# A change to a kernel

A Trainium2 kernel in raw Bass. Each change is traced through the code before it is run; then its result is given, and at the end why.

## The inputs

The reference program's inputs, by name, type and shape:

~~~text
L0_attn_a_x: float32 [4, 1024, 256]
L0_attn_a_w_qkv: float32 [256, 768]
L0_attn_a_w_out: float32 [256, 256]
L0_attn_a_ln_scale: float32 [16]
L0_attn_a_ln_bias: float32 [16]
L0_attn_b_delta: float32 [256, 16, 1]
L0_attn_b_alpha: float32 [256, 16, 1]
L0_attn_b_beta: float32 [256, 16, 1]
L0_attn_b_gamma: float32 [256, 16]
L0_ffn_gate_w: float32 [16, 256]
L0_ffn_w1: float32 [16, 352, 256]
L0_ffn_w2: float32 [16, 256, 176]
L0_ffn_shared_w1: float32 [704, 256]
L0_ffn_shared_w2: float32 [256, 352]
~~~

## The kernel

This version passes the check below. Parts that the changes do not touch are left out, as marked.

~~~python
from contextlib import ExitStack
import numpy as np
import concourse.bass as bass
from concourse import mybir
F32 = mybir.dt.float32
F32R = mybir.dt.float32r
BF16 = mybir.dt.bfloat16
ACT = mybir.ActivationFunctionType
ALU = mybir.AluOpType
AX = mybir.AxisListType
P = 128
B, N, E = 4, 1024, 256
H, D = 16, 16
KE = E // P
NT = N // P
G = 4
# ... lines 17 to 21 left out
EPS = 1e-5
ONE = 1
NX, TOPK, IH, SH = 16, 6, 176, 352
# ... lines 25 to 34 left out
def attention(nc, x, w_qkv, w_out, ln_affine, rope, ident_in, x1):
    ctx = ExitStack()
    with ctx:
        def sb(name, shape, dt=F32):
            return ctx.enter_context(nc.sbuf_tensor(name, shape, dt))
# ... lines 40 to 50 left out
        neg_half = sb("neg_half", [P, G])
# ... lines 52 to 58 left out
        mv = sb("mv", [P, NT, 2])
        rstd = sb("rstd", [P, NT])
        pad = sb("pad", [P, 1])
        eps = sb("eps", [P, G])
# ... lines 63 to 124 left out
        S = lambda n: psum[:, 2 * (n % 2):2 * (n % 2) + 2, :]
# ... lines 126 to 136 left out
        ITEMS = 2 * QUAD
        TOTAL = NU * ITEMS
        def item(n):
# ... lines 140 to 167 left out
        ORDER = sorted(((unit, *k) for unit in range(-1, NU + 1) for k in turns(unit)),
                       key=lambda k: ITEMS * k[0] + turns(k[0])[k[1:]])
# ... lines 170 to 178 left out
        FIRST, END = -ITEMS - 4, TOTAL + 30
        DMAS = 2 * 3 * 2
        def place_first(engine, j):
            high = sq[:, 2 * j:2 * j + 2, :].rearrange("p c n -> p (c n)")
            low = cs[:, 2 * j:2 * j + 2, :].rearrange("p c n -> p (c n)")
            for c in range(4):
                for part, rows in enumerate(((high, high, low), (high, low, high))[j]):
                    for half in range(2):
                        engine.dma_start((qt, kt)[j][64 * half + D * part:64 * half + D * part + D, 0, c, :].bitcast(F32),
                                         rows[64 * half + D * c:64 * half + D * c + D, :]).then_inc(s_first[c // 2], 16)
        block = ctx.enter_context(nc.Block())
        @block.sync
        def _(sp):
# ... lines 192 to 211 left out
            def place(w, j):
# ... lines 213 to 223 left out
                for part, of in enumerate(((0, 0, 1), (0, 1, 0))[j]):
                    for half in range(2):
                        sp.dma_start(to[64 * half + D * part:64 * half + D * part + D, w % 2].bitcast(F32),
                                     by_head[w % 2, j, of, 64 * half:64 * half + 64, :].rearrange("(c d) n -> d c n", d=D)).then_inc(s_qk, 16)
# ... lines 228 to 254 left out
        def _(pool):
            pool.memset(v[:], 1.0).then_inc(s_made, 1)
            pool.memset(neg_half[:], -0.5).then_inc(s_made, 1)
            pool.memset(eps[:], EPS).then_inc(s_made, 1)
            pool.memset(head_eps[:], EPS).then_inc(s_made, 1)
            pool.wait_ge(s_made, 4)
            def token_rstd(b, g):
# ... lines 262 to 264 left out
                pool.tensor_tensor(r, mv[:, G * g:G * g + G, 1], eps[:], ALU.add).then_inc(s_eps, 1)
                pool.wait_ge(s_eps, n + 1)
                pool.tensor_tensor(r, r, neg_half[:, 0:G], ALU.pow).then_inc(s_rstd, 1)
            def causal(n):
# ... lines 269 to 271 left out
                if pool_squares(n):
                    pool.wait_ge(s_q1, n + 1)
                    pool.tensor_tensor(d, d, d, ALU.mult).then_inc(s_ad1, 1)
# ... lines 275 to 290 left out
        def _(act):
# ... lines 292 to 335 left out
            def deviation(unit):
                n = TURN[unit, "V", 0]
                act.wait_ge(s_t, n + 1)
                act.activation(rec, T(n)[:, 0:P], ACT.Sqrt, bias=head_eps[:]).then_inc(s_ta, 1)
            def high(unit, c):
                act.wait_ge(s_td, N_TD[TURN[unit, "R", c] + 1])
                act.activation(sq[:, c, :].bitcast(F32R), cs[:, c, :], ACT.Identity, bias=affine[:, 1:2]).then_inc(s_hi, 1)
# ... lines 343 to 379 left out
        def _(dve):
# ... lines 381 to 390 left out
            def normalise(b, i):
                if i % G == 0:
                    dve.wait_ge(s_rstd, NG * b + i // G + 1)
                dve.tensor_scalar(xa[:, i, :], xa[:, i, :], mv[:, i, 0:1], rstd[:, i:i + 1],
                                  ALU.subtract, ALU.mult).then_inc(s_xn, 1)
            def square(n):
# ... lines 397 to 400 left out
                dve.tensor_tensor(t, t, t, ALU.mult).then_inc(s_a, 1)
            def norm(m):
# ... lines 403 to 412 left out
                dve.tensor_tensor(to, o[:, :, :, 0:D], r.unsqueeze(3).to_broadcast([P, G, Q, D]),
                                  ALU.mult).then_inc(s_nrm, 1)
            def low_rows(unit, i):
                dve.wait_ge(s_xh, 4 * (unit // 2 + 1) + i + 1)
                dve.tensor_tensor(xl[:, i // 2, i % 2, :], T(TURN[unit, "XT", i]), xh[:, i // 2, i % 2, :].bitcast(F32),
                                  ALU.subtract).then_inc(s_td, 1)
            def low_out(unit, i):
                dve.wait_ge(s_aT, 4 * (unit // 2 - 1) + i + 1)
                dve.tensor_tensor(at_l[:, i % 2, :], T(TURN[unit, "AO", i]), at_h[:, i % 2, :].bitcast(F32),
                                  ALU.subtract).then_inc(s_td, 1)
            def rotate(unit, c):
# ... lines 424 to 436 left out
                dve.tensor_tensor(t[:, 1, :], bank, sines[:, GT * g:GT * g + GT], ALU.mult).then_inc(s_td, 1)
# ... lines 438 to 440 left out
            def standard(unit, c):
                n = TURN[unit, "R", c]
                dve.wait_ge(s_t, n + 1)
                dve.tensor_tensor(cs[:, c, :], cs[:, c, :], T(n), ALU.mult).then_inc(s_td, 1)
            def low(unit, c):
                dve.wait_ge(s_hi, 4 * (unit + 1) + c + 1)
                dve.scalar_tensor_tensor(out=cs[:, c, :].bitcast(F32R), in0=cs[:, c, :], scalar=affine[:, 1:2],
                                         in1=sq[:, c, :], op0=ALU.add, op1=ALU.subtract).then_inc(s_lo, 1)
            def residual(unit, y):
# ... lines 450 to 453 left out
                dve.tensor_tensor(t, t, T(TURN[unit, "Y", y]).rearrange("p (t e) -> p t e", e=E), ALU.add).then_inc(s_td, 1)
# ... lines 455 to 467 left out
            dve.tensor_tensor(wq_l[:, :, 2 * E:], wq_f[:, :, 2 * E:], wq_h[:, :, 2 * E:].bitcast(F32), ALU.subtract).then_inc(s_wl, 1)
            for i in range(G, NT):
                normalise(0, i)
            for n in range(FIRST, END):
# ... lines 472 to 502 left out
                if n == 20 - ITEMS:
                    dve.wait_ge(s_wh, 6)
                    dve.tensor_tensor(wo_l[:], wo_f, wo_h[:].bitcast(F32), ALU.subtract).then_inc(s_wl, 1)
        @block.tensor
        def _(pe):
# ... lines 508 to 586 left out
            def scores(n):
                unit, ql, u, pair = item(n)
                if unit == 0 and n % QUAD == 0:
                    pe.wait_ge(s_first[ql], 16 * 2 * 3 * 2 * 2)
                elif n % ITEMS == 0:
# ... lines 592 to 595 left out
                for j, col, tiles in BLOCKS[u][1]:
                    w = len(tiles) * P
                    for half in range(2):
                        lo = 64 * half
                        last = pe.matmul(S(n)[:, half, col:col + w], kt[lo:lo + 3 * D, unit % 2, c, j * P:(j + 1) * P],
                                         qt[lo:lo + 3 * D, unit % 2, c, tiles[0] * P:tiles[0] * P + w], start=True, stop=True)
                last.then_inc(s_s, 1)
            def values(n):
                unit, ql, u, _ = item(n)
# ... lines 605 to 652 left out
                    if kind == "AO":
                        transpose_out(unit, i)
                    if kind == "Y":
                        if unit == 2 and i == 0:
                            pe.wait_ge(s_wl, 2)
                        project_out(unit, i)
                    if kind == "V":
                        variance(unit)
NEVER = (-2.0 ** 98, -2.0 ** 99, -2.0 ** 100)
def ffn_schedule(groups, blocks, gate_first, put_off):
# ... lines 663 to 676 stand in the diff
    def parts(job):
        if job[0] == "places":
            return (0.6, 0.3, 0.45, 0.5)
        if job[0] == "weights":
            return (0.45,) + (0.55, 0.3) * len(groups[job[1]])
        return COST[job[0]]
    def add(ready, rank, *job):
        jobs.append((ready, rank, len(jobs) + len(pos), job))
    def allowed(job):
        kind = job[0]
        if kind == "stat":
            if job[1] == 1 and not all(p in shared_at and landed.get(group[p], 1e9) <= t for p in holder(job[2])):
                return False
            return sum(k[0] == "norm" and pos[k] < n for k in pos) > len(order) - 4
        if kind == "places":
            return job[1] == 0 or ("weights", job[1] - 1) in pos
        return True
    def free(q):
        return all(landed.get(group[p], 1e9) <= t and shared_at.get(p, 1e9) < n - 1 for p in holder(q))
    def holder(q):
        return [p for p in (*range(4), *range(NT, q + NT)) if p % 5 == (q + NT) % 5][-1:]
    def hindered():
        return any(j[3][:2] == ("stat", 1) and j[0] <= t + 2 and any(p not in shared_at for p in holder(j[3][2])) for j in jobs)
    def urgency(entry):
        _, rank, number, job = entry
        if job[:2] == ("stat", 0) and job[2] > len(start):
            rank = 1.5
        return rank, number
    def finished(job):
# ... lines 706 to 712 stand in the diff
        elif kind == "norm" and key[0] == 1:
            add(t + 2, 2, "lag", key[1])
        elif kind == "lag":
            at_act.setdefault(n + 1, []).append(("silu", key[0]))
            add(t + 2.5, 2, "conv", key[0])
        elif kind == "conv":
            add(t, 2, "stat", 2, key[0])
        elif kind == "choose":
            g = group[key[0]]
            if key[0] == groups[g][-1]:
                at_pe.setdefault(n + 1, []).append(("ranks", g))
                add(t + 2, 1, "places", g)
        elif kind == "places":
            g = key[0]
            units.extend((dve_t + 0.5, "scatter", q, b) for q in groups[g] for b in range(B))
            at_pe.setdefault(n + 1, []).append(("experts", g))
            add(t + 2, 1, "table", g)
            add(t, 1, "shift", g)
        elif kind == "shift":
            at_act.setdefault(n + 1, []).append(("exp", key[0]))
            add(t + 3, 1, "weights", key[0])
# ... lines 734 to 740 stand in the diff
        if split < SPLITS:
            need.append(1e9)
        if before >= 0:
            need.append(pos.get(("norm", 2, before), 1e9) if before < NT else
                        pos.get(("more", before) if before in put_off else ("rows", before, B - 1), 1e9) + 5)
        if q >= 2:
            need.append(pos.get(("conv", q - 2) if q - 2 < NT else ("rows", q - 2, B - 1), 1e9))
        if q >= NT:
            need.append(pos.get(("conv", q - NT), 1e9) + 5)
        if q not in put_off:
            need.append(shared_at.get(q, 1e9) + 7)
        return max(need) + 1
    sums_at = {}
    waiting = []
    while True:
        item = None
        if n >= 0:
            q = len(start)
            if items and items[-1][0] == "S" and items[-1][2:] != (B - 1, 1):
                _, q0, b0, h0 = items[-1]
                item = ("S", q0, b0, 1) if h0 == 0 else ("S", q0, b0 + 1, 0)
            elif items and items[-1][0] == "L" and items[-1][2] != B - 1:
                item = ("L", items[-1][1], items[-1][2] + 1)
            elif q < TT and pos.get(("norm", 0, q) if q < NT else ("norm", 2, q - NT), 1e9) + 4 <= n:
                start[q] = n
                item = ("L", q, 0) if q in gate_first else ("S", q, 0, 0)
                if q in gate_first and q not in put_off:
                    soon.append(("S", q, 0, 0))
            elif soon and (q <= NT or not (left and landed.get(left[0][1], 1e9) + 3 <= t) or hindered()):
                item = soon.pop(0)
            elif left and landed.get(left[0][1], 1e9) + 3 <= t:
                item = left.pop(0)
                if not left or left[0][1] != item[1]:
                    last_r[item[1]] = n
            elif not left and len(start) == TT and late:
                item = late.pop(0)
        if n >= 0 and item is None and (left or len(start) < TT):
            t += 0.25
        else:
            if item is not None:
# ... lines 781 to 787 stand in the diff
            for g in [g for g in last_r if last_r[g] + 6 == n]:
                gathers.extend((t, "gather", q, b) for q in groups[g] for b in range(B))
            for q in [q for q in close_at if close_at[q] + 1 == n and (q % 1 == 0) and (items[close_at[q]][2] == B - 1)]:
                add(t, 1, "choose", q)
                del close_at[q]
            if norms and norms[0][0] <= t and (norms[0][1][1] != 1 or free(norms[0][1][2])) and not at_act.get(n):
                job = norms.pop(0)[1]
                at_act[n], at_act[n + 1] = [(*job, 0)], [(*job, 1)]
                n += 1
                finished(job)
                n -= 1
            dve_t = max(dve_t, t + 0.4)
            if item is not None and item[0] != "L":
                dve_t += 0.44 + (0.08 if item[0] == "S" and item[3] == 0 else 0)
            if split < SPLITS and (n in (FIRST + 2, FIRST + 3) or n > 0 and n % 4 == 2):
                dve_t += 0.38
                split += 1
            while dve_t < t + 1.8:
                if running is None:
                    for r in [r for r in waiting if r[0] <= dve_t][:1]:
# ... lines 808 to 814 left out
                        waiting.remove(r)
                        add(dve_t, 3, "rows", q, b)
                    able = [j for j in jobs if j[0] <= dve_t and allowed(j[3])]
                    if not able:
                        break
                    pick = min(able, key=urgency)
                    jobs.remove(pick)
                    running = [pick[3], 0]
                    if pick[3][0] == "stat":
                        order.append(pick[3])
                job, i = running
                at_dve.setdefault(n, []).append((*job, i))
                dve_t += parts(job)[i]
                running[1] += 1
                if running[1] == len(parts(job)):
                    running = None
                    finished(job)
# ... lines 832 to 838 stand in the diff
            t = max(t, dve_t - 2.45)
# ... lines 840 to 851 stand in the diff
                pool_t += 4.3
                if (q, b) == (groups[group[q]][-1], B - 1):
                    landed[group[q]] = pool_t + 2
                continue
            ok = gathers and gathers[0][0] <= pool_t and all(landed.get(g, 1e9) <= pool_t for g in alias)
            if ok:
                _, what, q, b = gathers[0]
                j = B * q + b - 4
                ok = j < 0 or pos.get(("rows", j // B, j % B), 1e9) < n
            if ok:
                gathers.pop(0)
                pool.append((what, q, b))
                pool_t += 4.3
                waiting.append((pool_t + 1.7, q, b))
                continue
            pool_t += 0.1
    return items, start, at_dve, at_act, at_pe, pool, {k[1:]: i for i, k in enumerate(order)}, pos, sums_at, FIRST, n + 6
def feed_forward(nc, x1, w1, w2, gate, taps_in, ident_in, weights_t, x3, out):
    ctx = ExitStack()
    with ctx:
        def sb(name, shape, dt=F32):
            return ctx.enter_context(nc.sbuf_tensor(name, shape, dt))
# ... lines 874 to 876 left out
        U32, I32 = mybir.dt.uint32, mybir.dt.int32
# ... lines 878 to 880 left out
        TT = 2 * NT
        GROUPS = [range(0, 2), range(2, 5), range(5, 8), range(8, 11), range(11, 14), range(14, 16)]
        GROUP = {q: g for g, tiles in enumerate(GROUPS) for q in tiles}
        NBK = [(TOPK * B * P * len(tiles) + NX * (P - 1)) // P for tiles in GROUPS]
        WE = 2 * IH
        PUT_OFF = range(TT - 4, TT)
        GATE_FIRST = (*GROUPS[0], *range(NT, TT))
        items, START, at_dve, at_act, at_pe, POOL, ROOT, POS, SUMS_AT, FIRST, END = ffn_schedule(GROUPS, NBK, GATE_FIRST, PUT_OFF)
# ... lines 889 to 893 left out
        late = lambda n: items[n][0] == "S" and items[n][1] in PUT_OFF
# ... lines 895 to 903 left out
        S_LAST = {q: items.index(("S", q, B - 1, 1)) for q in range(TT)}
        by_time = lambda table: {n: [k for k in table if table[k] == n] for n in set(table.values())}
# ... lines 906 to 909 left out
        before = sb("before", [P, P], F32R)
# ... lines 911 to 915 left out
        ysh = sb("ysh_sb", [P, 2, B, E])
        NXI, NY = 5, 4
        xin = sb("xin", [P, NXI, E])
        xt = sb("xt", [P, 3, E])
        sg = sb("sg", [P, 2, IH])
        ac = sb("ac", [P, 2, 240])
        ah = sb("ah", [P, 2, E], F32R)
        al = sb("al", [P, 2, E], F32R)
        yo = sb("yo", [P, NY, E])
# ... lines 925 to 934 stand in the diff
        rest = sb("rest", [P, B, NX + 2])
        top = sb("top", [P, B, 8])
        MB = 3 * B
        lg = sb("lg", [P, 2, MB, NX + 2])
        mx = sb("mx", [P, MB])
        mask = sb("mask", [P, 2, MB, NX], F32R)
        comb = sb("comb", [P, MB, NX])
        slot = sb("slot", [P, MB, NX])
        slots = sb("slots", [P, MB, 8])
        idx = sb("idx", [P, 3, MB, 8], U32)
# ... lines 945 to 949 left out
        ex = sb("ex", [P, 1])
        block_no = sb("block_no", [P, 1])
        table = sb("table", [1, 3, P], I32)
# ... lines 953 to 960 left out
        xn = lambda q: rows[:, 4 * (q - 4):4 * (q - 4) + 4] if 4 <= q < NT else xn5[:, q % 5]
# ... lines 962 to 965 left out
            if e == NX:
                return ws[:, k * (WE + NX):(k + 1) * (WE + NX)]
            return w[:, min(e, NX), k * WE:(k + 1) * WE]
        def w2_of(e):
            return wd[:, e]
        GU = lambda n: psum[:, n % 2, :]
        XT = psum[:, 2, 0:E]
        AT = lambda n: psum[:, 4 + n % 2, 0:E]
        Y = lambda m: psum[:, 6 + m % 2, 0:E]
# ... lines 975 to 982 stand in the diff
        s_w1 = sem("f_w1")
        s_acc = [sem(f"f_acc{i}") for i in range(3)]
        s_ysh = [sem(f"f_ysh{i}") for i in range(2)]
        s_out = [sem(f"f_out{i}") for i in range(3)]
        s_xi = [sem(f"f_xi{i}") for i in range(NXI)]
        s_ys = [sem(f"f_ys{i}") for i in range(NY)]
        s_rows = [sem(f"f_rows{i}") for i in range(4)]
        s_sc = [sem(f"f_sc{g}") for g in range(len(GROUPS))]
        SCATTERED = [16 * TOPK * B * len(tiles) for tiles in GROUPS]
# ... lines 992 to 1000 left out
        LOADS = [sum(1 for r in ((0, P), (P, IH), (P, IH)) for _ in pieces(e * IH + r[0], e * IH + r[1])) for e in EXPERTS]
        LANDED = [16 * sum(LOADS[i % 4:i + 1:4]) for i in range(len(EXPERTS))]
        W1_LOADS = [sum(1 for _ in pieces(e * IH, e * IH + IH)) for e in EXPERTS]
        block = ctx.enter_context(nc.Block())
        @block.sync
        def _(sp):
            tile_rows = lambda dram, q: dram[:, q % NT, :, :].rearrange("b p e -> p b e")
            def load_rows(q):
                if q >= 3:
                    sp.wait_ge(s["xn"], q - 2)
# ... lines 1011 to 1021 left out
            def down_rows(i):
                e, to = EXPERTS[i], stage(i)
                if i >= 4:
                    sp.wait_ge(s["wl"], 2 * (i - 3))
# ... lines 1026 to 1034 left out
            def block_rows(n):
                _, g, i = items[n]
# ... lines 1037 to 1042 left out
            def block_out(n):
                m = OIX[n]
                sp.wait_ge(s["y"], m + 1)
                if is_r(n):
                    _, g, i = items[n]
                    if i == 0 and g >= 3:
                        sp.wait_ge(s["sum1"], B * (GROUPS[g - 3][-1] + 1))
                    to = ys[g % 3][i * P:i * P + P, :]
                else:
                    _, q, b, _ = items[n]
                    to = shared[q // NT, b, q % NT]
                sp.dma_start(to, yo[:, m % NY]).then_inc(s_ys[m % NY], 16)
            def summands(q):
                use = NT + q
                before_ = q - 3
                if before_ < 0:
                    sp.wait_ge(s["xn"], use - 2)
                else:
                    if before_ < NT:
                        sp.wait_ge(s["xn"], NT + before_ + 1)
# ... lines 1063 to 1070 left out
                if 2 <= q < NT + 2:
                    sp.wait_ge(s["sum3"], q - 1)
                sp.wait_ge(s["wl"], 2 * len(EXPERTS))
                if q >= 2:
                    sp.wait_ge(s["sum1"], B * (q - 1))
                sp.dma_start(ysh[:, q % 2], tile_rows(shared[q // NT], q)).then_inc(s_ysh[q % 2], 16)
            def rows_out(q):
                if q < NT:
                    sp.wait_ge(s["sum3"], q + 1)
                elif q in PUT_OFF:
                    sp.wait_ge(s["more"], q + 1 - PUT_OFF[0])
                else:
                    sp.wait_ge(s["sum1"], B * q + B)
                sp.dma_start(tile_rows(x3 if q < NT else out, q), acc[:, (NT + q) % 3]).then_inc(s_out[(NT + q) % 3], 16)
            load_rows(0)
            sp.dma_start(ident[:], ident_in).then_inc(s["const"], 16)
            sp.dma_start(taps_raw, taps_in).then_inc(s["taps_in"], 16)
            for k in range(KE):
# ... lines 1089 to 1095 stand in the diff
            sp.wait_ge(s["taps_d"], 1)
            sp.wait_ge(s["taps_a"], 3)
            load_rows(2)
            early = 2
            SUMS = by_time(SUMS_AT)
            OUTS = by_time({q: POS["conv", q] + 3 if q < NT else POS[("more", q) if q in PUT_OFF else ("rows", q, B - 1)] + 3 for q in range(TT)})
            LOADS_AT = by_time({q: POS["norm", 0, q - 3] + 1 for q in range(3, NT)})
            for n in range(FIRST, END):
                for i in ([early] if n % 4 == 1 and early < len(EXPERTS) else []):
                    gate_up_rows(i)
                    down_rows(i)
                    early += 1
                for q in LOADS_AT.get(n, ()):
                    load_rows(q)
                if 0 <= n + 4 < NI and is_r(n + 4):
                    block_rows(n + 4)
                if 0 <= n - 5 < NI and closes(n - 5) and not late(n - 5):
                    block_out(n - 5)
                for q in OUTS.get(n, ()):
                    rows_out(q)
                for q in SUMS.get(n, ()):
                    summands(q)
            for i in range(3):
# ... lines 1119 to 1153 stand in the diff
                if spaces[0] > 1:
                    pool.wait_ge(s["space"], spaces[0] - 1)
                pool.tensor_tensor(spaced[:], ident[:], ident[:], ALU.add).then_inc(s["space"], 1)
            def scatter(q, b):
                g = GROUP[q]
                if b == 0 and q == GROUPS[g][0]:
                    pool.wait_ge(s["idx"], g + 1)
                    if g >= 3:
                        pool.wait_ge(s["t"], XIX(LAST[g - 3]) + 1)
                for k in range(TOPK):
                    at = idx[:, g % 3, local(q, b), k:k + 1]
                    pool.indirect_dma_start(xs[g % 3][0:NBK[g] * P, :], bass.IndirectOffsetOnAxis(at, 0), xn(q)[:, b, :],
                                            None).then_inc(s_sc[g], 16)
                    space()
            def gather(q, b):
                g, j = GROUP[q], B * q + b
                if b == 0 and q == GROUPS[g][0]:
                    stored(pool, LAST[g])
                    if g == 0:
                        for i in (1, 2):
                            pool.wait_ge(s_sc[i], SCATTERED[i])
                if j >= 4:
                    pool.wait_ge(s["sum1"], j - 3)
                for k in range(TOPK):
                    at = idx[:, g % 3, local(q, b), k:k + 1]
                    pool.indirect_dma_start(rowset(q, b)[:, k, :], None, ys[g % 3][0:NBK[g] * P, :],
# ... lines 1180 to 1188 stand in the diff
        @block.scalar
        def _(act):
            def high(n):
                i = XIX(n)
                act.wait_ge(s["t"], i + 1)
                if i >= 3:
                    act.wait_ge(s["g"], USERS[i - 3] + 1)
                act.activation(xt[:, i % 3], XT, ACT.Copy).then_inc(s["x"], 1)
            def silu(n):
# ... lines 1198 to 1201 left out
                act.activation(sg[:, f % 2], GU(n)[:, 0:IH], ACT.Silu).then_inc(s["sg"], 1)
            def high_act(n):
# ... lines 1204 to 1207 left out
                act.activation(ah[:, f % 2], AT(f), ACT.Copy).then_inc(s["ah"], 1)
            def output(n):
                m = OIX[n]
                act.wait_ge(s["d"], FIX[n] + 1)
                if late(n):
                    _, q, b, _ = items[n]
                    if q - 2 in PUT_OFF:
                        act.wait_ge(s["more"], q - 1 - PUT_OFF[0])
                    else:
                        act.wait_ge(s["sum1"], B * (q - 1))
# ... lines 1218 to 1222 left out
            def exp(g):
                act.wait_ge(s["sm"], g + 1)
                t = lg[:, g % 2, 0:B * len(GROUPS[g]), 0:NX]
                act.activation(t, t, ACT.Exp).then_inc(s["ex"], 1)
                act.activation(warm[:, 0:1], warm[:, 0:1], ACT.Silu)
            def conv_silu(q):
                act.wait_ge(s["conv"], q + 1)
                z = ysh[:, q % 2]
                act.activation(z, z, ACT.Silu).then_inc(s["silu"], 1)
            def norm(which, q, part):
                k, of = ROOT[which, q], acc[:, (q if which == 0 else NT + q) % 3]
                to = xn(q if which == 0 else NT + q)
                if part == 0:
                    act.wait_ge(s["root"], k + 1)
                    if which == 1:
# ... lines 1238 to 1240 left out
                for b in (2 * part, 2 * part + 1):
                    last = act.activation(to[:, b], of[:, b], ACT.Identity, scale=rstd[:, k % 4, b:b + 1], bias=bias[:, k % 4, b:b + 1])
                    last.then_inc(s["norm"], 1)
                if part and which != 1:
                    act.wait_ge(s["norm"], B * k + B)
                    act.activation(warm[:, 1:2], warm[:, 1:2], ACT.Copy).then_inc(s["xn"], 1)
            def split(i):
                act.wait_ge(s_stage[i % 4], LANDED[i])
                to = w2_of(EXPERTS[i])
                act.activation(to[:, 0:E], stage(i)[:, 0], ACT.Copy).then_inc(s["wh"], 1)
# ... lines 1251 to 1257 stand in the diff
                act.wait_ge(s["taps_p"], r + 1)
                act.activation(taps[:, 2 * r:2 * r + 2], psum[:, r, :].rearrange("p (m e) -> p m e", e=E), ACT.Copy).then_inc(s["taps_a"], 1)
            act.activation(warm[:, 0:1], warm[:, 0:1], ACT.Silu)
            done = 0
            for n in range(FIRST, END):
                if 0 <= n < NI and full(n):
                    silu(n)
                if 0 <= n + 2 < NI and own_x(n + 2):
                    high(n + 2)
                if n in (FIRST + 1, FIRST + 2) or (n > 0 and n % 4 == 1 and done < len(EXPERTS)):
                    split(done)
                    done += 1
# ... lines 1270 to 1273 left out
                for what, *key in at_act.get(n, ()):
                    if what == "exp":
                        exp(*key)
                    elif what == "norm":
                        norm(*key)
                    else:
                        conv_silu(*key)
        @block.vector
        def _(dve):
            links = [0]
            def link(ins):
                links[0] += 1
                ins.then_inc(s["link"], 1)
                dve.wait_ge(s["link"], links[0])
            def link_apart(ins):
                link(ins)
                dve.memset(pad[:], 0.0)
            def tap_columns():
                sd, sa, be, ga = (tw[:, i] for i in range(4))
                dve.wait_ge(s["taps_a"], 1)
                link(dve.tensor_tensor(sa, sd, sa, ALU.mult))
                link(dve.tensor_tensor(be, be, ga, ALU.mult))
                link(dve.tensor_tensor(be, be, sa, ALU.mult))
                link(dve.tensor_scalar(be, be, float(1.0 / 16) ** 0.5, None, ALU.mult))
                link(dve.tensor_scalar(sa, sa, -1.0, 1.0, ALU.mult, ALU.add))
                for m in range(LAGS):
                    link(dve.reduce_sum(kcol[:, m], be, AX.X))
                    if m < LAGS - 1:
                        link(dve.tensor_tensor(be, be, sa, ALU.mult))
                zd = diag.rearrange("p (m k n) -> p m k n", m=LAGS, k=KE)
                for m in range(LAGS):
                    for k in range(KE):
                        last = dve.tensor_scalar(zd[:, m, k], ident[:], kcol[:, m, k:k + 1], None, ALU.mult)
                last.then_inc(s["taps_d"], 1)
            def split(i):
                to = w2_of(EXPERTS[i])
                dve.wait_ge(s["wh"], 2 * i + 2)
                dve.tensor_tensor(to[:, E:2 * E], stage(i)[:, 0], to[:, 0:E].bitcast(F32), ALU.subtract).then_inc(s["wl"], 1)
                rem = to[64:P, 2 * E:3 * E]
                dve.tensor_tensor(rem, stage(i)[64:P, 1], rem.bitcast(F32), ALU.subtract).then_inc(s["wl"], 1)
            def summed(which, q):
                return acc[:, (q if which == 0 else NT + q) % 3]
            def stat(which, q, part):
                k, of = ROOT[which, q], summed(which, q)
                if part == 0:
                    if k >= 4:
                        dve.wait_ge(s["norm"], B * (k - 3))
                    if which == 0:
                        dve.wait_ge(s_acc[q % 3], 16 * (q // 3 + 1))
                    else:
                        dve.wait_ge(s["sum1" if which == 1 else "sum3"], B * q + B if which == 1 else q + 1)
                if part < 2:
                    for b in (2 * part, 2 * part + 1):
# ... lines 1327 to 1336 stand in the diff
                if full(n):
                    dve.wait_ge(s["sg"], FIX[n] + 1)
                if gates(n):
                    q, b = items[n][1:3]
                    dve.tensor_copy(lg[:, GROUP[q] % 2, local(q, b), 0:NX], u[:, WE:WE + NX]).then_inc(s["lgc"], 1)
                if full(n):
                    f = FIX[n]
                    if f >= 2:
                        dve.wait_ge(s["a"], f - 1)
                    t, to = sg[:, f % 2], ac[:, f % 2]
                    dve.tensor_tensor(to[:, IH:240], t[:, 112:IH], u[:, IH + 112:2 * IH], ALU.mult)
                    dve.tensor_tensor(to[:, 0:IH], t, u[:, IH:2 * IH], ALU.mult).then_inc(s["m"], 1)
            def low_act(n):
                f = FIX[n]
                dve.wait_ge(s["ah"], f + 1)
                dve.tensor_tensor(al[:, f % 2], AT(f), ah[:, f % 2].bitcast(F32), ALU.subtract).then_inc(s["al"], 1)
            def choose(q, part):
                g, lo = GROUP[q], local(q, 0)
                t = lg[:, g % 2, lo:lo + B]
                if part == 0:
                    dve.wait_ge(s["lgc"], B * q + B)
                    for b in range(B):
                        last = dve.max(top[:, b], t[:, b, 0:NX])
                    link(last)
                    link_apart(dve.tensor_copy(top[:, :, TOPK:8], t[:, :, NX:NX + 2]))
                else:
                    for b in range(B):
                        last = dve.match_replace(rest[:, b], top[:, b], t[:, b], NEVER[2])
                    link(last)
                    if g >= 2 and q == GROUPS[g][0]:
                        dve.wait_ge(s["rank"], g - 1)
                    dve.tensor_scalar(mask[:, g % 2, lo:lo + B], rest[:, :, 0:NX], NEVER[2], None, ALU.is_equal).then_inc(s["mask"], 1)
            def places(g, part):
                nb = B * len(GROUPS[g])
                to = slot[:, 0:nb]
                if part == 0:
                    dve.wait_ge(s["rank"], g + 1)
                    link(dve.tensor_scalar(base[:], COUNT, 1.0 / P, (P / 2 - 0.5) / P, ALU.mult, ALU.add))
                    dve.tensor_scalar(nbk[:], base[:], ROUND, ROUND, ALU.add, ALU.subtract)
                    link(dve.tensor_scalar(cnt[:, 0, 8:], base[:], ROUND, ROUND, ALU.add, ALU.subtract))
                    for i, step in enumerate((1, 2, 4, 8)):
                        of, to_ = cnt[:, i % 2], cnt[:, 1 - i % 2]
                        link(dve.tensor_tensor(to_[:, 8:], of[:, 8:], of[:, 8 - step:8 + NX - step], ALU.add))
                    ends = cnt[:, 0, 8:]
                    dve.tensor_scalar(le[:], ends, block_no[:], None, ALU.is_le)
                    link(dve.tensor_tensor(base[:], ends, nbk[:], ALU.subtract))
                    dve.reduce_sum(ex[:], le[:], AX.X)
                    link(dve.tensor_scalar(base[:], base[:], float(P), 1.0, ALU.mult, ALU.add))
                    dve.tensor_scalar(ex[:], ex[:], float(NX - 1), None, ALU.min)
                elif part == 1:
                    link(dve.tensor_tensor(to, RANK(nb).rearrange("p (b e) -> p b e", e=NX),
                                           base[:].unsqueeze(1).to_broadcast([P, nb, NX]), ALU.add))
                    link_apart(dve.tensor_tensor(to, to, mask[:, g % 2, 0:nb].bitcast(F32), ALU.mult))
                elif part == 2:
                    for b in range(nb // 2):
                        dve.max(slots[:, b], slot[:, b])
                else:
                    for b in range(nb // 2, nb):
                        last = dve.max(slots[:, b], slot[:, b])
                    link(last)
                    dve.tensor_scalar(idx[:, g % 3, 0:nb], slots[:, 0:nb], -1.0, None, ALU.add).then_inc(s["idx"], 1)
            def shift(g, part):
                nb = B * len(GROUPS[g])
                t = lg[:, g % 2, 0:nb, 0:NX]
                link(dve.reduce_max(mx[:, 0:nb], t, AX.X))
                dve.tensor_tensor(t, t, mx[:, 0:nb].unsqueeze(2).to_broadcast([P, nb, NX]), ALU.subtract).then_inc(s["sm"], 1)
            def weights(g, part):
                nb = B * len(GROUPS[g])
                if part == 0:
                    t, m = lg[:, g % 2, 0:nb, 0:NX], mx[:, 0:nb]
                    dve.wait_ge(s["ex"], g + 1)
                    link(dve.reduce_sum(m, t, AX.X))
                    link(dve.reciprocal(m, m))
                    link(dve.tensor_tensor(comb[:, 0:nb], t, m.unsqueeze(2).to_broadcast([P, nb, NX]), ALU.mult))
                    link(dve.tensor_tensor(comb[:, 0:nb], comb[:, 0:nb], mask[:, g % 2, 0:nb].bitcast(F32), ALU.mult))
# ... lines 1412 to 1414 left out
                if part % 2:
                    link(dve.tensor_tensor(pick, slot[:, lo:lo + B].unsqueeze(2).to_broadcast(shape),
                                           slots[:, lo:lo + B, 0:TOPK].unsqueeze(3).to_broadcast(shape), ALU.is_equal))
                    link(dve.tensor_tensor(pick, pick, comb[:, lo:lo + B].unsqueeze(2).to_broadcast(shape), ALU.mult))
                else:
                    link(dve.reduce_sum(wt[:, g % 3, lo:lo + B], pick, AX.X))
            def table_out(g, part):
                dve.wait_ge(s["tb"], g + 1)
                if g >= 3:
                    dve.wait_ge(s["g"], LAST[g - 3] + 1)
                dve.tensor_copy(table[:, g % 3], EXPERT).then_inc(s["tab"], 1)
            def add_rows(q, b, part):
# ... lines 1427 to 1434 left out
                if part == 3:
                    dve.tensor_tensor(sums[0], sums[0], sums[1], ALU.add).then_inc(s["sum1"], 1)
                    return
                for k in (2 * part, 2 * part + 1):
                    t, row, weight = sums[k % 2], rowset(q, b)[:, k], wt[:, g % 3, local(q, b), k:k + 1]
                    if k == 1 and q in PUT_OFF:
                        last = dve.tensor_scalar(t, row, weight, None, ALU.mult)
                    else:
                        last = dve.scalar_tensor_tensor(out=t, in0=row, scalar=weight, in1=t, op0=ALU.mult, op1=ALU.add)
                link(last)
            def add_shared(q, part):
                dve.wait_ge(s["y"], OIX[items.index(("S", q, B - 1, 1))] + 1)
                dve.wait_ge(s["sum1"], B * q + B)
                t = acc[:, (NT + q) % 3]
                dve.tensor_tensor(t, t, ysh[:, q % 2], ALU.add).then_inc(s["more"], 1)
            def lag_sum(q, part):
                y, z = xn(q + NT), ysh[:, q % 2]
                over = lambda m, count: taps[:, m].unsqueeze(1).to_broadcast([P, count, E])
                if part == 0:
                    dve.wait_ge(s["norm"], B * ROOT[1, q] + B)
                    dve.wait_ge(s["taps_a"], 5)
                    link(dve.tensor_tensor(z, y, over(0, B), ALU.mult))
                elif part == 1:
                    link(dve.tensor_tensor(lag[:], y[:, 0:3], over(1, 3), ALU.mult))
                elif part == 2:
                    link(dve.tensor_tensor(z[:, 1:], z[:, 1:], lag[:], ALU.add))
                else:
                    m, count = (2, 2) if part == 3 else (3, 1)
                    t = lag[:, 0:count]
                    link(dve.tensor_tensor(t, y[:, 0:count], over(m, count), ALU.mult))
# ... lines 1465 to 1467 left out
                    else:
                        last.then_inc(s["conv"], 1)
            def add_convolution(q, part):
                dve.wait_ge(s["silu"], q + 1)
                t = acc[:, (NT + q) % 3]
                dve.tensor_tensor(t, t, ysh[:, q % 2], ALU.add).then_inc(s["sum3"], 1)
            tap_columns()
            done = 0
# ... lines 1476 to 1505 left out
        def _(pe):
            def taps_to_all():
                pe.wait_ge(s["taps_d"], 1)
                pe.wait_ge(s["taps_a"], 3)
                for r in range(2):
# ... lines 1511 to 1513 left out
                    last.then_inc(s["taps_p"], 1)
            expert = {}
            def transpose_rows(n):
# ... lines 1517 to 1523 left out
                else:
                    q, b = items[n][1:3]
                    pe.wait_ge(s["xn"], q + 1)
# ... lines 1527 to 1530 left out
            def gate_up(n):
                pe.wait_ge(s["x"], XIX(n) + 1)
                if n >= 2 and gates(n - 2):
                    pe.wait_ge(s["lgc"], LIX[n - 2] + 1)
# ... lines 1535 to 1543 left out
                if is_r(n):
                    _, g, i = items[n]
                    if RIX[n] == 0:
                        pe.wait_ge(s_w1, 16 * KE * sum(W1_LOADS[2:]))
                    if i == 0:
                        pe.wait_ge(s["tab"], g + 1)
# ... lines 1550 to 1561 left out
            def transpose_act(n):
                f = FIX[n]
                pe.wait_ge(s["m"], f + 1)
                if f >= 2:
                    pe.wait_ge(s["al"], f - 1)
# ... lines 1567 to 1569 left out
            def down(n):
                m, f = OIX[n], FIX[n]
                pe.wait_ge(s["al"], f + 1)
# ... lines 1573 to 1575 left out
                if n == 0:
                    pe.wait_ge(s["wl"], 4)
                if is_r(n) and RIX[n] == 0:
                    pe.wait_ge(s["wl"], 2 * len(EXPERTS))
# ... lines 1580 to 1589 left out
            def ranks(g):
                tiles = GROUPS[g]
                nb = B * len(tiles)
                pe.wait_ge(s["mask"], tiles[-1] + 1)
                if g:
                    pe.wait_ge(s["tab"], g)
# ... lines 1596 to 1601 left out
                last.then_inc(s["rank"], 1)
            def experts(g):
                pe.wait_ge(s["idx"], g + 1)
                pe.matmul(EXPERT, ex[:], ident[:], start=True, stop=True, skip_group_check=True).then_inc(s["tb"], 1)
            pe.wait_ge(s["const"], 16)
            taps_to_all()
            pe.wait_ge(s["taps_a"], 5)
# ... lines 1609 to 1684 left out
~~~

## The check

Each version is built for the chip and then run in the instruction-level simulator with its race detector on. The run must end, and the outputs must be finite and agree with the reference within bounds. A version can fail by a data race, a semaphore race, a deadlock, NaN or inf, wrong values, a read of memory that it has not written, or a refusal by the build. The simulator fills memory that was never written with NaN and refuses most reads of bytes that still belong to an earlier tile. The race detector takes semaphore waits and drains, with what follows from them, as order. Queue order serves between TensorE's matmuls and transposes, except in the row-tile case below; on another engine it does not order a compute instruction's write after an earlier compute instruction's read, whatever the distance. It also counts as data races, when nothing orders them, two engines on one PSUM bank and 32-partition quadrant, reads included; two matmuls from different row tiles of one tiling mode into one bank and quadrant; and two Pool instructions in which different Q7 cores both read or both write the same 16 partitions, the cores being counted from each operand's start partition. A wait on an engine's compute instruction covers its earlier compute instructions. Most reads of SBUF or PSUM bytes last written under another tensor's name are refused, padding included.

## Change 1, to the kernel above

~~~diff
--- before.py
+++ after.py
@@ -663,14 +663,14 @@
     TT = 2 * NT
     group = {q: g for g, tiles in enumerate(groups) for q in tiles}
     alias = {group[q] for q in range(4, NT)}
-    COST = {"stat": (0.4, 0.45, 0.3), "choose": (0.4, 0.55), "table": (0.05,), "shift": (0.3,),
+    COST = {"stat": (0.4, 0.45, 0.45, 0.55, 0.4), "choose": (0.4, 0.55), "table": (0.05,), "shift": (0.3,),
             "rows": (0.45, 0.45, 0.45, 0.2), "lag": (0.55, 0.45, 0.45, 0.6, 0.4), "conv": (0.55,), "more": (0.55,)}
     FIRST, SPLITS = -10, NX + 2
     items, start, at_dve, at_act, at_pe, pool, order = [], {}, {}, {}, {}, [], []
     jobs = [(FIRST + 1.0 + q, 0, q, ("stat", 0, q)) for q in range(3)]
-    roots, units, gathers, done, pos, landed = [], [], [], {}, {}, {}
+    units, gathers, done, pos, landed = [], [], {}, {}, {}
     left = [("R", g, i) for g in range(len(groups)) for i in range(blocks[g])]
-    close_at, shared_at, last_r = {}, {}, {}
+    close_at, shared_at, shared_t, last_r = {}, {}, {}, {}
     soon, norms = [], []
     late = [("S", q, 0, 0) for q in put_off]
     pool_t, dve_t, t, n, split, running = float(FIRST), float(FIRST), float(FIRST), FIRST, 0, None
@@ -706,7 +706,7 @@
         pos[job] = n
         kind, *key = job
         if kind == "stat":
-            roots.append((dve_t, job))
+            norms.append((dve_t + 0.4, ("norm", *job[1:])))
         elif kind == "norm" and key[0] == 0:
             if key[1] + 3 < NT:
                 add(t + 4, 0, "stat", 0, key[1] + 3)
@@ -734,7 +734,7 @@
         elif kind == "rows" and key[1] == B - 1 and key[0] < NT:
             add(t, 2, "stat", 1, key[0])
         if kind == "rows" and key[1] == B - 1 and key[0] in put_off:
-            add(max(t, shared_at.get(key[0], 1e9) + 5), 2, "more", key[0])
+            add(max(t, shared_t.get(key[0], 1e9) + 5), 2, "more", key[0])
     def sums_from(q):
         before = q - 3
         need = [pos.get(("norm", 0, NT + q - 3), 1e9)] if before < 0 else []
@@ -781,7 +781,7 @@
                 if item[0] == "S" and item[3] == 0 and item[1] not in gate_first or item[0] == "L":
                     close_at[item[1]] = n
                 if item[0] == "S" and item[2:] == (B - 1, 1):
-                    shared_at[item[1]] = n
+                    shared_at[item[1]], shared_t[item[1]] = n, t
                     if ("rows", item[1], B - 1) in pos and item[1] in put_off:
                         jobs[:] = [(t + 5 if j[3] == ("more", item[1]) else j[0], *j[1:]) for j in jobs]
                 items.append(item)
@@ -832,7 +832,7 @@
             for q in range(TT):
                 if q not in sums_at and sums_from(q) <= n:
                     sums_at[q] = n
-            if not (left or late or soon or norms or jobs or roots or units or gathers or waiting or running) and len(start) == TT \
+            if not (left or late or soon or norms or jobs or units or gathers or waiting or running) and len(start) == TT \
                     and ("more", TT - 1) in pos:
                 break
             extra = 0.7 if any(w[0] == "ranks" for w in at_pe.get(n, ())) else 0.0
@@ -840,12 +840,6 @@
             t += (0.25 if item and item[0] == "L" else 1.0) + extra
             n += 1
         while pool_t <= t:
-            if roots and roots[0][0] <= pool_t:
-                _, job = roots.pop(0)
-                pool.append(("root", *job[1:]))
-                pool_t += 1.5
-                norms.append((pool_t + 0.7, ("norm", *job[1:])))
-                continue
             if units and units[0][0] <= pool_t:
                 _, what, q, b = units.pop(0)
                 pool.append((what, q, b))
@@ -925,10 +919,9 @@
         stats = sb("f_stats", [P, 4, B, 6])
         mv = sb("f_mv", [P, 4, B, 2])
         rstd = sb("f_rstd", [P, 4, B])
+        var = sb("f_var", [P, B])
+        half = sb("f_half", [P, B])
         bias = sb("f_bias", [P, 4, B])
-        zero = sb("f_zero", [P, B])
-        eps = sb("f_eps", [P, B])
-        neg_half = sb("f_half", [P, B])
         pad = sb("f_pad", [P, 1])
         spaced = sb("spaced", [P, P])
         warm = sb("warm", [P, 2])
@@ -975,8 +968,8 @@
         RANK = lambda nb: psum[:, 3, 0:nb * NX]
         COUNT = psum[:, 3, E:E + NX]
         EXPERT = psum[0:1, 3, 2 * E - P:2 * E]
-        names = """const made wh wl taps_in taps_a taps_v taps_d taps_p stat eps root xn lgc sm ex mask rank idx tb tab
-                   t x g sg m a ah al d y link sum1 lags conv silu sum3 more zero minus norm space""".split()
+        names = """const made wh wl taps_in taps_a taps_v taps_d taps_p root xn lgc sm ex mask rank idx tb tab
+                   t x g sg m a ah al d y link sum1 lags conv silu sum3 more norm space""".split()
         s = {n: sem("f_" + n) for n in names}
         s_stage = [sem(f"f_stage{i}") for i in range(4)]
         s_ws = sem("f_ws")
@@ -1089,7 +1082,7 @@
                 sp.dma_start(ws[:, k * (WE + NX) + WE:(k + 1) * (WE + NX)], gate[:, k * NX:(k + 1) * NX]).then_inc(s_ws, 16)
             for i in range(2):
                 gate_up_rows(i)
-            sp.wait_ge(s["made"], 7)
+            sp.wait_ge(s["made"], 5)
             load_rows(1)
             for i in range(2):
                 down_rows(i)
@@ -1119,35 +1112,20 @@
                 sp.wait_ge(s_out[i], 16 * len([q for q in range(TT) if (NT + q) % 3 == i]))
         @block.gpsimd
         def _(pool):
-            pool.memset(eps[:], EPS).then_inc(s["made"], 1)
-            pool.memset(neg_half[:], -0.5).then_inc(s["made"], 1)
             pool.memset(lg[:, :, :, NX:NX + 1].rearrange("p g b e -> p (g b e)"), NEVER[0]).then_inc(s["made"], 1)
             pool.memset(lg[:, :, :, NX + 1:].rearrange("p g b e -> p (g b e)"), NEVER[1]).then_inc(s["made"], 1)
             for i, lo in enumerate((0, 64)):
-                pool.wait_ge(s["made"], 4 + i)
+                pool.wait_ge(s["made"], 2 + i)
                 pool.memset(ysh[lo:lo + 16].rearrange("p a b e -> p (a b e)"), 0.0).then_inc(s["made"], 1)
-            pool.wait_ge(s["made"], 6)
+            pool.wait_ge(s["made"], 4)
             pool.memset(warm[:], 0.0).then_inc(s["made"], 1)
             pool.memset(cnt[:], 0.0).then_inc(s["made"], 1)
             pool.iota(block_no[:], [[0, 1]], base=0, channel_multiplier=1, allow_small_or_imprecise_dtypes=True).then_inc(s["made"], 1)
             pool.memset(tri, 1.0).then_inc(s["made"], 1)
-            pool.wait_ge(s["made"], 10)
+            pool.wait_ge(s["made"], 8)
             pool.affine_select(out=tri, in_=tri, compare_op=ALU.is_gt, fill=0.0, base=0, pattern=[[1, P]],
                                channel_multiplier=-1).then_inc(s["made"], 1)
-            pool.memset(zero[:], 0.0).then_inc(s["zero"], 1)
-            pool.wait_ge(s["zero"], 1)
             pool.wait_ge(s["const"], 16)
-            def root(which, q):
-                k = ROOT[which, q]
-                pool.wait_ge(s["stat"], k + 1)
-                r, minus = rstd[:, k % 4], bias[:, k % 4]
-                pool.tensor_tensor(r, mv[:, k % 4, :, 1], eps[:], ALU.add).then_inc(s["eps"], 1)
-                pool.tensor_tensor(minus, zero[:], mv[:, k % 4, :, 0], ALU.subtract).then_inc(s["minus"], 1)
-                pool.wait_ge(s["eps"], 2 * k + 1)
-                pool.tensor_tensor(r, r, neg_half[:], ALU.pow).then_inc(s["eps"], 1)
-                pool.wait_ge(s["eps"], 2 * k + 2)
-                pool.wait_ge(s["minus"], k + 1)
-                pool.tensor_tensor(minus, minus, r, ALU.mult).then_inc(s["root"], 1)
             spaces = [0]
             def space():
                 spaces[0] += 1
@@ -1180,9 +1158,7 @@
                                             bass.IndirectOffsetOnAxis(at, 0)).then_inc(s_rows[j % 4], 16)
                     space()
             for what, i, j in POOL:
-                if what == "root":
-                    root(i, j)
-                elif what == "scatter":
+                if what == "scatter":
                     scatter(i, j)
                 else:
                     gather(i, j)
@@ -1251,7 +1227,7 @@
                 act.activation(to[:, 2 * E:3 * E], stage(i)[:, 1], ACT.Copy).then_inc(s["wh"], 1)
             act.wait_ge(s["taps_in"], 16)
             act.activation(tw[:, 0:2], tw[:, 0:2], ACT.Sigmoid).then_inc(s["taps_a"], 1)
-            act.wait_ge(s["made"], 11)
+            act.wait_ge(s["made"], 9)
             act.activation(before[:], tri, ACT.Copy).then_inc(s["taps_a"], 1)
             act.activation(ones[:], tri, ACT.Identity, scale=0.0, bias=1.0).then_inc(s["taps_a"], 1)
             for r in range(2):
@@ -1327,10 +1303,21 @@
                         last = dve.bn_stats(stats[:, k % 4, b], of[:, b])
                     if part:
                         link_apart(last)
-                else:
+                y, h = rstd[:, k % 4], half[:]
+                if part == 2:
                     for b in range(B):
                         last = dve.bn_aggr(mv[:, k % 4, b], stats[:, k % 4, b])
-                    last.then_inc(s["stat"], 1)
+                    link(last)
+                    link(dve.tensor_scalar(var[:], mv[:, k % 4, :, 1], EPS, None, ALU.add))
+                    link(dve.tensor_scalar(h.bitcast(I32), var[:].bitcast(I32), 1, None, ALU.logical_shift_right))
+                    link(dve.tensor_scalar(y.bitcast(I32), h.bitcast(I32), -1.0, float(0x5F3759DF), ALU.mult, ALU.add))
+                for _ in range({3: 2, 4: 1}.get(part, 0)):
+                    link(dve.tensor_tensor(h, y, y, ALU.mult))
+                    link(dve.tensor_tensor(h, h, var[:], ALU.mult))
+                    link(dve.tensor_scalar(h, h, -0.5, 1.5, ALU.mult, ALU.add))
+                    link(dve.tensor_tensor(y, y, h, ALU.mult))
+                if part == 4:
+                    dve.scalar_tensor_tensor(out=bias[:, k % 4], in0=mv[:, k % 4, :, 0], scalar=-1.0, in1=y, op0=ALU.mult, op1=ALU.mult).then_inc(s["root"], 1)
             def product(n):
                 dve.wait_ge(s["g"], n + 1)
                 u = GU(n)
~~~

### Trace

1. The hunks, in order.
 - The cost table makes "stat" five parts (0.4, 0.45, 0.45, 0.55, 0.4). The `roots` list goes and `shared_t` comes.
 - `finished` puts "norm" straight into `norms` at `dve_t + 0.4`. "more" becomes ready at `shared_t + 5`, no longer `shared_at + 5`. The pool's root branch and the `roots` term of the exit test go.
 - Buffers: `var` and `half` [P, B] come; `zero`, `eps`, `neg_half` go.
 - Semaphores `stat`, `eps`, `zero`, `minus` go.
 - The `made` thresholds drop by 2: SP 7 to 5, Pool 4+i to 2+i, 6 to 4, 10 to 8, ACT 11 to 9.
 - Pool loses three memsets, `root()` and its dispatch.
 - Vector `stat` gains parts 3 and 4 and now increments `root`.

2. The `made` count.
 - Pool increments: the two `lg` memsets give 1, 2. The loop waits 2, `ysh` gives 3; it waits 3, `ysh` at partition 64 gives 4. After a wait on 4: `warm` 5, `cnt` 6, `iota` 7, `tri` 8; after a wait on 8, `affine_select` 9.
 - Each old threshold less 2 names the same instruction: SP's 5 is `warm`, ACT's 9 is the finished `tri`.
 - The memset at partition 64 puts partitions 64 to 79 on other cores than the full-height memsets do; the waits on 3 and 4 fence it on both sides.
 - An unseen wait on `made` in the omitted Vector or Tensor lines cannot be ruled out. The printed consumers need none: PE passes `taps_a` 5, which ACT reaches only past `made` 9, and `lg` and `cnt` users come behind PE's `g` and `rank`.

3. Removed waits. `pool.wait_ge(s["zero"], 1)` also fenced `affine_select`. What does Pool do next? It issues scatters behind `idx` g+1, and those come through `rank` from PE, which multiplies with ACT's copy of `tri`. Order survives without the fence. `s["stat"]`, `s["eps"]` and `s["minus"]` were waited on only inside `root`.
 - Could the old Pool waits have covered the gathers' writes over `rows`, where `xn(4..7)` lives? `gather` itself waits `stored(pool, LAST[g])` and `s_sc[1]`, `s_sc[2]`. Groups 1 and 2 are tiles 2 to 7, and their scatters follow `idx`, hence the logits of those tiles, hence PE's transposes of them. Those reads are covered.

4. The Vector chain, k=0, part 2. Four `bn_aggr` write `mv[:, 0, b]`; `link(last)` waits, and a wait covers the earlier three.
 - `var` = mv[...,1]+EPS, linked. `h` = bits of var shifted right by 1, linked. `y` = -h + 0x5F3759DF in an int32 view, linked.
 - First readers: `var` and `half` are written under their own names before any read, and `y` is the `rstd` slot written there too.
 - Part 3 runs two Newton rounds, each of four linked instructions; part 4 runs one, then `scalar_tensor_tensor` writes bias = (mean * -1) * y and increments `root`.
 - Every read follows a wait on its writer, in-place updates included. No tensor of this chain is a pointer scalar, so the stale-scalar hazard of the Trainium skill (VectorE: DVE Perf Modes) has nothing to bite on, and the waits would cover it.

5. Are the values right? The skill's raw-bit mode makes the logical shift exact. The mult/add runs in fp32: h is near 5.3e8, so its conversion rounds to multiples of 32; the constant, 1597463007, rounds to a multiple of 128, and so may a result above 2^30. An error near a hundred units in the last place is about 1e-5 relative, far below the seed's 3.4%.
 - Three rounds take 3.4% to about 1.7e-3, then 5e-6, then fp32 rounding. The loop table `{3: 2, 4: 1}` gives exactly three. The integer result is near 0x3F800000 and positive, so it fits int32.
 - h is then reused as a float in `tensor_tensor(h, y, y, ...)`, fully overwritten first. The sign and the product of bias match ACT's `scale*in + bias`.

6. Slot reuse across calls. `var` and `half` have one copy. Can two stats interleave? `running` holds one job until all its parts are emitted, so no; products between parts use other buffers. The last unlinked instruction of k reads `mv` and `rstd` slot k%4. The next writer is stat k+4, which at part 0 waits `norm` >= B*(k+1). ACT's norm k waited `root` k+1, so both the Vector reads and the ACT reads are past. For k=23 the wait is 4*20=80, made by norms 0 to 19.
 - `norm` and `root` each count in `order`, since `norms` is first in, first out and stats finish in the order they are picked.

7. Does the schedule deadlock on norm? `finished(stat)` runs in the Vector loop of step n; the pop sits above that loop, so norm lands at n+1 or later, after all five parts are placed. `allowed` needs norms with pos < n in number above len(order)-4: for the stat numbered 4, at least one norm placed, matching its wait on `norm` 4.

8. "more" timing. `add_shared` waits `y` of the last S item, which needs that item's `low_act` on the same Vector queue; a placement too early would hang. Late items start only when `left` is empty and all tiles have started, so the idle 0.25 branch is off, no ranks remain, and t grows about 1 per step. Readiness at shared_t+5 with `dve_t < t + 1.8` puts it at least 4 steps after the item. The branch for rows that came first already used `t + 5`, the same measure. The placement of `low_act` in the Vector loop is left out, so the margin cannot be counted exactly.
 - A delay the other way: ACT's `output` for tile 14 waits `more` of tile 12. Eight items of tile 13 stand between, and tile 12's rows come from group 4's gathers, about 52 units long, beside group 5's 63 R blocks. Removing roots only frees Pool.

9. Legality. Every new operand is SBUF fp32 or an int32 view of one, on the Vector engine, over 128 partitions from quadrant 0. The `tensor_scalar` with None and a single op is the form used elsewhere, and an integer output is already produced for `idx`. Space falls by one [P, B] tensor.

10. Weighing. No certain fault appears. The remaining doubts are an unseen `made` threshold or the late "more" placement (a hang), then a builder objection to the bit-level ops. The riskiest new access is the Vector writing `rstd` and `bias` slots that ACT reads; `dve.wait_ge(s["norm"], B * (k - 3))` and ACT's wait on `root` close it. The forecast is that it should pass.

Verdict before the run: it passes the check (chance of passing: 82 in 100).

### Result

The version passed the check.

## Why change 1 passed

A near version deadlocked:

~~~text
DeadlockException: Deadlock detected!
simulate(): machine quiescent with 68 timeline(s) still parked — deadlock:
  core 0 I-13745: parked on SemWait { wait: SyncWait { sync_type: semaphore, id: 142, ant_name: Some("f_made"), wait_mode: sem_ge_imm, wait_value: Some(9), wait_reg: None }, receive_overhead_ns: 8 }
  core 0 I-21006: parked on SemWait { wait: SyncWait { sync_type: semaphore, id: 186, ant_name: Some("f_acc1"), wait_mode: sem_ge_imm, wait_value: Some(16), wait_reg: None }, receive_overhead_ns: 7 }
[cut]
~~~

From that version to this one (the hunks that bear on the fault; 3 others are left out):

~~~diff
--- before.py
+++ after.py
@@ -1114,5 +1116,5 @@
             pool.memset(lg[:, :, :, NX + 1:].rearrange("p g b e -> p (g b e)"), NEVER[1]).then_inc(s["made"], 1)
             for i, lo in enumerate((0, 64)):
-                pool.wait_ge(s["made"], 4 + i)
+                pool.wait_ge(s["made"], 2 + i)
                 pool.memset(ysh[lo:lo + 16].rearrange("p a b e -> p (a b e)"), 0.0).then_inc(s["made"], 1)
             pool.wait_ge(s["made"], 4)
~~~

The easiest place to break is Pool's start-up count on `made`. Change 1 removes the `eps` and `neg_half` memsets, so only the two `lg` memsets increment before the loop, and the count there is 2. `pool.wait_ge(s["made"], 2 + i)` asks for 2 and then 3, which the previous instructions supply. The later waits were lowered to match: 4, 8, SP's 5 and ACT's 9.

The near version kept `4 + i`. Pool waits for 4 with 2 increments issued, and every later increment of `made` stands behind that wait on Pool's own queue. The message shows the consequences: ACT is parked on `f_made` at 9, and a wait for `f_acc1` at 16 fits Vector's `stat(0, 1)`, because `load_rows(1)` sits behind SP's wait for 5. Pool's own parked wait is not among the printed lines; it follows from the code. The deciding rule also comes from the code: a wait must be reachable by increments that are not queued behind it.

Three other hunks between the two versions are not printed, and the near version's run stopped before any values could be compared. Here each Newton step is linked, and `dve.wait_ge(s["norm"], B * (k - 3))` protects the reused `rstd` and `bias` slots.

The trace in hindsight. The forecast was right. Step 2 decided it: it counted 2 before the loop and met each threshold in turn, exactly where the near version stuck.

Recounted: stat 23 waits 4*20 = 80; group 4 has 12 gather units of 4.3, about 52; group 5 has 63 blocks; the rounds give about 1.7e-3, then 5e-6.

Step 2 left an unseen `made` threshold open and step 8 an unseen `low_act` placement; the pass settles both for the checker. It also settles step 10's doubt about the builder and the bit-level operations. Nothing here was run on a chip.

To carry over. When increments are removed from the front of a counted semaphore, recount every wait on it in order, including waits on the incrementing engine itself, since a threshold left high there blocks all later increments.
